# A change to a kernel

A Trainium2 kernel in raw Bass. Each change is traced through the code before it is run; then its result is given, and at the end why.

## The inputs

From the reference program:

~~~python
kernel_name = 'mk_gnn_preln_d2_gnn_r8_3ab9ff'
~~~

The reference program's inputs, by name, type and shape:

~~~text
x: float32 [12500, 64]
src: int32 [400000]
dst: int32 [400000]
edge_attr_64: float32 [400000, 64]
edge_weight: float32 [400000]
L0_gnn_W: float32 [64, 64]
L0_gnn_b: float32 [64]
L1_gnn_global_attr: float32 [512, 64]
L1_gnn_W1: float32 [192, 64]
L1_gnn_b1: float32 [64]
L1_gnn_W2: float32 [64, 64]
L1_gnn_b2: float32 [64]
L1_gnn_W3: float32 [64, 64]
L1_gnn_b3: float32 [64]
L1_gnn_g1: float32 [64]
L1_gnn_bt1: float32 [64]
L1_gnn_g2: float32 [64]
L1_gnn_bt2: float32 [64]
L1_gnn_g3: float32 [64]
L1_gnn_bt3: float32 [64]
~~~

## The kernel

This version passes the check below. Parts that the changes do not touch are left out, as marked.

~~~python
import concourse.bass as bass
from concourse import mybir
from contextlib import ExitStack
N = 12500
E = 400000
D = 64
P = 128
B = -(-N // P)
LAST = N - (B - 1) * P
NPAD = B * P
W = D + 1
T = 25
TT = E // P
CS = TT // T
ST = 5
KS = T // ST
KB = ST * B
UB = 5
HU = 7
HV = 16
HT = 15
HP = -(-TT // HT) * HT
HG = 42 * HT
HS = -(-HP // HG)
# ... lines 25 to 31 stand in the diff
NB = NT // TA
SPAN = 7
# ... lines 34 to 50 stand in the diff
GP = GB // 2
COLS = B // 2 * P
BAD = P - LAST
H0 = 4 * P
H1 = GC - H0
# ... lines 56 to 64 stand in the diff
    ds = bass.ds
    src_v = src.rearrange("(p t) -> p t", p=P)
    ea_v = ea.rearrange("(p t) d -> p (t d)", p=P)
    chunk_of = [a[0:EG].rearrange("(c t) -> c t", t=TG) for a in (src, dst, ew)]
    tile_v = [a[EG:E].rearrange("(t e) -> t e", e=P) for a in (src, dst, ew)]
# ... lines 70 to 80 left out
    with ctx:
        def sb(name, shape, dt=f32):
            return ctx.enter_context(nc.sbuf_tensor(name, shape, dt))
        def sem(name):
            return ctx.enter_context(nc.semaphore(name))
        VT = sb("VT", [P, (B + 1) * P])
        AT = sb("AT", [P, (B + 1) * P])
        Hs = sb("Hs", [P, B * D])
        S1 = sb("S1", [P, HP // 2 + 1 + UB * T * W])
# ... lines 90 to 96 left out
        EB = HP // 2 + 1
        hi_b = S1[:, 0:EB].bitcast(bf16)[:, 0:HP]
        src_i = S1[:, EB + 3 * T * W:EB + 3 * T * W + TT].bitcast(i32)
        es = S1[:, EB:EB + UB * T * W].rearrange("p (q t w) -> p q t w", q=UB, t=T)
        gat = S1[:, 0:2 * TG * D].rearrange("p (q n) -> p q n", q=2)
# ... lines 102 to 108 stand in the diff
        cmask = AT[0:HR, 12230:12230 + HC]
        dig_f = VT[0:2, DB:DB + 2 * KB].rearrange("p (k n) -> p k n", k=2)
        hots_u = [a[:, 0:HU * HG // 2].bitcast(bf16).rearrange("p (g k t) -> p g k t", k=HU, t=HT) for a in (VT, AT)]
        hots_v = [a[:, HU * HG // 2:DB].bitcast(bf16).rearrange("p (g k t) -> p g k t", k=HV, t=HT) for a in (VT, AT)]
        v_i = AT[:, DB:DB + TT].bitcast(i32)
# ... lines 114 to 148 left out
        prel = sb("prel", [P, 2, UT])
        iota_i = sb("iota_i", [P, P], i32)
        iota_f = sb("iota_f", [P, P])
        iota_b = sb("iota_b", [P, P], bf16)
        mod_i = sb("mod_i", [P, P], i32)
        pid_i = sb("pid_i", [P, 1], i32)
        pid_f = sb("pid_f", [P, 1])
        pmod_i = sb("pmod_i", [P, 1], i32)
        pmod_f = sb("pmod_f", [P, 1])
        ident = sb("ident", [P, P])
        fold = sb("fold", [P, P])
        before = sb("before", [P, P])
        before_h = sb("before_h", [P, P], f16)
        ones_h = sb("ones_h", [P, P], f16)
        ones = sb("ones", [P, P])
# ... lines 164 to 166 left out
        bases2 = sb("bases2", [P, NP])
# ... lines 168 to 177 left out
        base_w = sb("base_w", [P, 2], i32)
        bases = sb("bases", [P, 2 * RB])
        bases_i = sb("bases_i", [1, 2 * RB], i32)
        outs = sb("outs", [P, 1])
        nf_f = sb("nf_f", [1, 1])
# ... lines 183 to 210 stand in the diff
        mod_f = S1[:, EB + 2600:EB + 2600 + P]
        rt_i = S1[:, EB + 2800:EB + 2800 + 2 * HR].rearrange("p (k n) -> p k n", k=2).bitcast(i32)
        rt_f = S1[:, EB + 3050:EB + 3050 + 2 * HR].rearrange("p (k n) -> p k n", k=2)
        ct_i = S1[:, EB + 3300:EB + 3300 + HC].bitcast(i32)
# ... lines 215 to 231 left out
        bias = sb("bias", [P, 3])
        PS = ctx.enter_context(nc.psum_tensor("PS", [P, 8 * 512], f32))
        def bank(n, width, parts_n=P):
            return PS[0:parts_n, n * 512:n * 512 + width]
        A_ps = [bank(n, KH) for n in range(3)]
# ... lines 237 to 246 stand in the diff
        cntT_ps = bank(6, HU, HV * ST)
        ex_ps = bank(7, HV * ST, HU)
        tot_ps = PS[0:HU, 7 * 512 + 100:7 * 512 + 101]
        rb_ps = PS[0:HU, 7 * 512 + 102:7 * 512 + 103]
        row_ps = bank(4, (B + 1) * ST, 2)
# ... lines 252 to 256 left out
        pair_ps = [bank(n, P, W) for n in (2, 3)]
# ... lines 258 to 290 left out
        s_pt = sem("pair_tables_ready")
# ... lines 292 to 298 left out
        s_sc = [sem(f"edge_rows_scattered_{q}") for q in range(UB)]
# ... lines 300 to 312 left out
        s_bso = sem("bases_stored")
        s_bl = sem("bases_loaded")
# ... lines 315 to 323 stand in the diff
        s_Hd = sem("batch_rows_product")
        s_MT = sem("batch_rows_in_sbuf")
        s_Mp = sem("batch_rows_transposed")
        s_Ms = sem("batch_rows_transposed_in_sbuf")
        s_ro = sem("row_one_hots_ready")
        s_aw = sem("batch_product")
        s_gm = [sem("chunk_loaded_even"), sem("chunk_loaded_odd")]
        s_g = [sem("gathered_even"), sem("gathered_odd")]
        s_S = sem("chunk_one_hots_ready")
# ... lines 333 to 339 stand in the diff
        s_cs = sem("counts_stored")
        s_cl = sem("counts_loaded")
# ... lines 342 to 365 left out
        s_b1 = sem("first_bias_ready")
        s_y = sem("normed_ready")
# ... lines 368 to 374 stand in the diff
            def load_rows(c, q):
                sp.dma_start(src_c[:, q, :], src_v[:, ds(c * T, T)]).then_inc(s_es[q], 16)
                sp.dma_start(es[:, q, :, 0:D],
                             ea_v[:, ds(c * T * D, T * D)].rearrange("p (t d) -> p t d", d=D)).then_inc(s_es[q], 16)
            def load_x(to):
# ... lines 380 to 390 stand in the diff
            sp.dma_start(src_i, src_v).then_inc(s_src, 16)
            sp.wait_ge(s_zero, 1)
            sp.dma_start(units_v[E // UT:NU * P, :], zrow).then_inc(s_da, 16)
            load_x(X1)
            for n, w in enumerate((w0, w1[0:D, :], w1[D:2 * D, :], w2, w3)):
# ... lines 396 to 403 left out
            for o in (0, D):
                sp.dma_start(w1c[:, o:o + D], w1[2 * D:3 * D, :]).then_inc(s_w, 16)
# ... lines 406 to 415 stand in the diff
            sp.dma_start(dst_all, dst_chunks).then_inc(s_da, 16)
            sp.dma_start(dst_rest, dst_batches).then_inc(s_da, 16)
            hv = h_tab.rearrange("(b p) d -> p b d", p=P)
            for i in range(NG):
                sp.wait_ge(s_Hs, i + 2)
                sp.dma_start(hv[:, i * GB:(i + 1) * GB, :],
                             Hs[:, i * GC:(i + 1) * GC].rearrange("p (b d) -> p b d", d=D)).then_inc(s_Ho[i % 2], 16)
                if i == 1:
                    sp.wait_ge(s_bs, 1)
                    sp.dma_start(base_d, base_f[0:RB, :]).then_inc(s_bso, 16)
                    sp.dma_start(basei_d, base_w[0:RB, :]).then_inc(s_bso, 16)
                    sp.wait_ge(s_bso, 32)
                    sp.dma_start(bases_i[:, :], basei_d.rearrange("(o c) f -> o (c f)", o=1)).then_inc(s_bl, 16)
                    with nc.allow_non_contiguous_dma(reason="one row for all partitions"):
                        sp.dma_start(bases[:, :], base_d.rearrange("(o c) f -> o (c f)", o=1).broadcast_to([P, 2 * RB])).then_inc(s_bl, 16)
# ... lines 431 to 445 stand in the diff
            def next_unit(p, q):
                sp.wait_ge(s_pp, p - LR + 1)
# ... lines 448 to 487 left out
            for i in range(NG):
                sp.wait_ge(s_o, i + 1)
                rows = o_rows[:, i % 2, :].rearrange("p (b d) -> p b d", d=D)
                nb = GB if i < NG - 1 else GB - 1
# ... lines 492 to 496 left out
        def _(pool):
# ... lines 498 to 508 left out
            g.iota(slot_i, pattern=[[0, TA], [1, SPAN]], base=0, channel_multiplier=0).then_inc(s_iota, 1)
            def scatter(c, q):
# ... lines 511 to 513 left out
                for t in range(T):
                    pool.indirect_dma_start(
                        out=sorted_d, out_offset=bass.IndirectOffsetOnAxis(ap=sidx[:, q, t:t + 1], axis=0),
                        in_=es[:, q, t, :], in_offset=None).then_inc(s_sc[q], 16)
            def gather(c, q, rounds):
                pool.wait_ge(s_gm[q], 48 * rounds)
                pool.wait_ge(s_wp, c + 1)
                pool.sem_inc(s_pace, 1)
                for t in range(TG):
# ... lines 523 to 533 stand in the diff
                gather(2 * i, 0, i + 1)
                gather(2 * i + 1, 1, i + 1)
            gather(CA - 1, 0, CA // 2 + 1)
            pool.wait_ge(s_wa, CA + 2)
            extra = pool.value_load(nf_i[0:1, 0:1], min_val=0, max_val=CS)
# ... lines 539 to 546 left out
        def _(act):
            act.wait_ge(s_const, 1)
            def column(c, q, rounds):
                act.wait_ge(s_es[q], 32 * rounds)
                nc.scalar.activation(es[:, q, :, D], src_c[:, q, :], ACT.Identity, bias=ones[:, 0:1]).then_inc(s_col, 1)
# ... lines 552 to 554 left out
            def deviation(n, q):
                act.wait_ge(s_var, n + 1)
                nc.scalar.activation(ln_r[:, q, :], ln_v[:, q, :], ACT.Sqrt, bias=eps_t[:, :], scale=1.0 / D).then_inc(s_std, 1)
# ... lines 558 to 561 left out
            nc.scalar.copy(hi_b[:, 0:TT], hi_i).then_inc(s_hb, 1)
# ... lines 563 to 565 left out
            for i in range(NG):
                if i + 1 < NG:
                    q = (i + 1) % 2
# ... lines 569 to 574 stand in the diff
                    nc.scalar.copy(A_out[:, h * (B // 2):(h + 1) * (B // 2), k * SPAN:(k + 1) * SPAN],
                                   A_ps[(2 * k + h) % 3].rearrange("p (h d) -> p h d", d=SPAN)).then_inc(s_ke, 1)
            def batch_rows(b):
                act.wait_ge(s_Hd, b + 1)
                nc.scalar.copy(MT_sb[:, :], MT_all).then_inc(s_MT, 1)
            def batch_columns(b):
                act.wait_ge(s_Mp, b + 1)
                nc.scalar.copy(M_sb[0:RA, :], M_ps).then_inc(s_Ms, 1)
            def tiles(b, before):
                batch_rows(before)
                for k in range(TA):
                    tile_weights(b, k)
                    if k == 2:
                        batch_columns(before)
            for k in range(TA):
# ... lines 590 to 600 stand in the diff
                act.wait_ge(s_gm[q], 48 * rounds)
                act.wait_ge(s_g[q], 16 * TG * rounds)
                for t in range(TG):
# ... lines 604 to 613 stand in the diff
                for h in range(2):
                    act.wait_ge(s_z, 2 * i + h + 1)
                    nc.scalar.activation(Rl[:, i * GC + h * H0:i * GC + H0 + h * H1], Z_ps[h], ACT.Relu,
                                         bias=bias[:, 0:1]).then_inc(s_r, 1)
# ... lines 618 to 624 left out
            for n in range(3):
                if n:
                    act.wait_ge(s_wr, n)
                    for i in range(NG):
                        for h in range(2):
                            act.wait_ge(s_z, 2 * NG * n + 2 * i + h + 1)
                            nc.scalar.activation(Rl[:, i * GC + h * H0:i * GC + H0 + h * H1], Z_ps[h], ACT.Relu,
                                                 bias=bias[:, n:n + 1]).then_inc(s_r, 1)
# ... lines 633 to 635 left out
                nc.scalar.activation(sq_s[0:D, COLS - BAD:COLS], Rl[0:D, COLS - BAD:COLS], ACT.Square,
                                     bias=st[0:D, 2:3], accum_out=st[0:D, 4:5]).then_inc(s_dev, 1)
# ... lines 638 to 640 left out
        def _(dve):
            V = nc.vector
            def fence():
                V.drain()
# ... lines 645 to 657 left out
            V.drain().then_inc(s_zero, 1)
# ... lines 659 to 667 left out
            V.memset(hi_b[:, TT:HP], -1.0)
            V.memset(v_b[:, TT:HP], -1.0)
            V.tensor_copy(node_f[:, :], node_i)
            V.tensor_copy(pid_f[:, :], pid_i[:, :])
# ... lines 672 to 677 stand in the diff
            V.tensor_scalar(ident[:, :], iota_f[:, :], pid_f[:, :], None, ALU.is_equal)
# ... lines 679 to 685 stand in the diff
            V.tensor_tensor(rt_f, rt_f, slot_m[:, 0:HR].unsqueeze(1).broadcast_to([P, 2, HR]), ALU.mult)
            fence()
            V.tensor_reduce(row_u[:, :], rt_f, AX.X, ALU.add)
# ... lines 689 to 698 left out
            V.tensor_reduce(slot_of[:, :], slot_m, AX.X, ALU.add)
            V.drain().then_inc(s_const, 1)
            V.drain().then_inc(s_ap, 4)
            V.drain().then_inc(s_ke, 3)
# ... lines 703 to 709 stand in the diff
                return 2 if n % NR == NR - 1 else n % NR % 2
            def one_hots(k, n):
                V.tensor_tensor(O[:, turn(n), :].rearrange("p (b s) -> p b s", s=ST),
                                iota_r[:, :].rearrange("p (b s) -> p b s", s=ST),
                                hi_b[:, ds(k * ST, ST)].unsqueeze(1).broadcast_to([P, B, ST]),
                                ALU.is_equal).then_inc(s_O, 1)
            def rank(k, n, q, last=False, freed=None):
                j = n % KS
                fence()
                dve.wait_ge(s_L, k + 1)
                if not last:
                    V.tensor_tensor(seen[:, :], seen[:, :], O[:, turn(n), :], ALU.add)
                    one_hots(k + 1, n + 1)
                hot = O[:, turn(n), :].rearrange("p (b s) -> p s b", s=ST)
                ranks_of = rank_ps[n % NR % 2].rearrange("p (b s) -> p s b", s=ST)
                at = pos_f[:, n // KS % 2, :]
                for s in range(ST):
                    done = V.tensor_tensor_reduce(out=Xr[:, n % NR % 2, s * B:(s + 1) * B], in0=hot[:, s, :], in1=ranks_of[:, s, :],
                                                  scale=1.0, scalar=0.0, op0=ALU.mult, op1=ALU.add,
                                                  accum_out=at[:, j * ST + s:j * ST + s + 1])
                done.then_inc(s_X, 1)
                if j == KS - 1:
                    fence()
                    if freed is not None:
                        dve.wait_ge(s_sc[q], freed)
                    V.tensor_copy(sidx[:, q, :], at).then_inc(s_pos, 1)
# ... lines 736 to 742 left out
            for i in range(HS):
# ... lines 744 to 751 left out
                for v in range(HV):
                    last = V.tensor_scalar(hots_v[i % 2][:, 0:n, v, :], v_g, float(v), None, ALU.is_equal)
# ... lines 754 to 821 left out
            def normalise(n, q, xc, sq, hg):
# ... lines 823 to 827 left out
                V.scalar_tensor_tensor(out=by_block(hg), in0=by_block(xc), scalar=0.0,
                                       in1=ln_q[:, :].unsqueeze(2).broadcast_to([P, GB, D]),
                                       op0=ALU.max, op1=ALU.mult).then_inc(s_h, 1)
            def table_rows(i):
                dve.wait_ge(s_Hp, i + 1)
                V.tensor_tensor(by_block(Hs[:, i * GC:(i + 1) * GC]), by_block(V_all),
                                brow[:, :].unsqueeze(1).broadcast_to([P, GB, D]), ALU.add).then_inc(s_Hs, 1)
# ... lines 835 to 837 left out
            for i in range(NG):
# ... lines 839 to 845 stand in the diff
            table_rows(NG - 1)
            starts = orow[:, :].rearrange("p (b s) -> p b s", s=ST)[:, :, 0]
            V.tensor_tensor(nrow[:, :], starts[:, 1:B + 1], starts[:, 0:B], ALU.subtract).then_inc(s_nr, 1)
# ... lines 849 to 880 left out
            V.drain().then_inc(s_cc, 1)
# ... lines 882 to 887 left out
            V.drain().then_inc(s_pt, 1)
            dve.wait_ge(s_cum, 1)
            V.tensor_scalar(outs[:, :], small_ps[:, 6:7], 0.5, OUTSIDE, ALU.is_gt, ALU.mult)
            V.tensor_scalar(nf_f[:, :], small_ps[0:1, 6:7], 0.5, float(CS), ALU.is_gt, ALU.mult)
            V.tensor_tensor(bias[:, 0:1], small_ps[:, 1:2], vecs[:, 0:1], ALU.add).then_inc(s_b1, 1)
            fence()
# ... lines 894 to 968 stand in the diff
            V.tensor_copy(iota_ps, iota_i[:, :])
            fence()
            def chunk(c, q, rounds):
                dve.wait_ge(s_gm[q], 48 * rounds)
# ... lines 973 to 977 left out
                V.tensor_tensor(S_oh.rearrange("p (t i) -> p t i", i=P),
                                iota_ps.unsqueeze(1).broadcast_to([P, TG, P]),
                                drel[:, 0:TG].unsqueeze(2).broadcast_to([P, TG, P]), ALU.is_equal).then_inc(s_S, 1)
            def add_chunk(c):
# ... lines 982 to 985 left out
                V.drain().then_inc(s_wa, 1)
            def add_chunk_odd(c):
                to = dve.value_load(bases_i[0:1, ds(2 * c, 1)], min_val=0, max_val=N - 1)
                dve.wait_ge(s_wp, c + 3)
                a = AT[0:D, ds(to, P)]
                V.tensor_tensor(a, a, win_ps[1], ALU.add)
                V.drain().then_inc(s_wa, 1)
# ... lines 993 to 1003 stand in the diff
                a = VT[0:W, ds(to, P)]
# ... lines 1005 to 1025 stand in the diff
                (add_chunk_odd if c % 2 == 0 else add_chunk)(c - 1)
                chunk(c, c % 2, c // 2 + 1)
                if c == 2 * NL + 2:
# ... lines 1029 to 1033 left out
                    V.tensor_tensor(cnt_s[:, :], cnt_s[:, :], node_f[:, :], ALU.mult).then_inc(s_rc, 1)
# ... lines 1035 to 1110 left out
        def _(pe):
            mm = nc.tensor.matmul
            pe.wait_ge(s_const, 1)
            def transpose_h(hg):
                for j in range(GP):
                    last = nc.tensor.transpose(T_ps[j], hg[:, j * P:(j + 1) * P], ident[:, :])
                return last
            def table_product(i):
# ... lines 1119 to 1122 left out
                for j in range(GP):
                    last = mm(V_ps[j], hT1[:, 0, j * P:(j + 1) * P], Wd[:, 0, :], start=True, stop=True)
# ... lines 1125 to 1133 left out
            def rank(k, n):
                pe.wait_ge(s_X, k + (n % NR == NR - 1))
                rank_product(k + 1, n + 1)
            for i in range(HS):
                pe.wait_ge(s_hot, i + 1)
                groups = (min(HP, (i + 1) * HG) - i * HG) // HT
                for g in range(groups):
                    last = mm(cnt_ps, hots_u[i % 2][:, g, :, :].rearrange("p k t -> p (k t)"),
# ... lines 1142 to 1148 left out
            mm(tot_ps, cntT[:, :], ones[0:HV * ST, 0:1], start=True, stop=True).then_inc(s_ex, 1)
            pe.wait_ge(s_tu, 1)
            mm(rb_ps, before[0:HU, 0:HU], tot_u[:, 0:1], start=True, stop=True).then_inc(s_rb, 1)
            pe.wait_ge(s_ou, 1)
            for u in range(HU):
                w = min(HV * ST, (B + 1) * ST - u * HV * ST)
                last = mm(row_ps[:, u * HV * ST:u * HV * ST + w], pick[:, u, :], off_u[:, 0:w], start=True, stop=True)
            last.then_inc(s_ob, 1)
            pe.wait_ge(s_dig, 1)
            rank_product(0, 0)
            for n in range(2 * KS):
                rank(n, n)
# ... lines 1161 to 1167 stand in the diff
            mm(st_ps[:, 1:2], nrow[:, :], ones[0:1, 0:1], start=True, stop=True).then_inc(s_st, 1)
            pe.wait_ge(s_cn, 1)
            mm(cum_ps, before[0:B, 0:B], stf[:, 3:4], start=True, stop=True).then_inc(s_cu, 1)
            pe.wait_ge(s_cc, 1)
            mm(beta_ps, ones[0:B, :], c1, start=True, stop=True)
            mm(dup_ps, ones[0:B, :], c2, start=True, stop=True).then_inc(s_bp2, 1)
# ... lines 1174 to 1184 stand in the diff
                mm(M_ps, MT_sb[:, :], fold[:, 0:D], start=True, stop=True).then_inc(s_Mp, 1)
            def batch_sum(b):
                pe.wait_ge(s_ro, b + 1)
                pe.wait_ge(s_Ms, b + 1)
                mm(aw_ps, M_sb[0:RA, :], roh[0:RA, :], start=True, stop=True).then_inc(s_aw, 1)
            def tiles(b, before=None):
                for k in range(TA):
                    pe.wait_ge(s_kh, TA * b + k + 1)
                    for h in range(2):
                        pe.wait_ge(s_ke, 2 * (TA * b + k) + h + 1)
                        for n in range(3):
                            last = mm(A_ps[(2 * k + h) % 3], wlo[:, k % 2, n, :], khot[:, k % 2, h * KH:(h + 1) * KH],
                                      start=(n == 0), stop=(n == 2))
                        last.then_inc(s_ap, 1)
                    if before is not None and k == 1:
                        batch_columns(before)
                    if before is not None and k == 5:
                        batch_sum(before)
            def batch_rows(b, h0, h1):
                if h0 == 0:
                    pe.wait_ge(s_ke, 2 * TA * b + 2 * TA + 3)
                for h in range(h0, h1):
# ... lines 1207 to 1234 stand in the diff
            def window(c, q):
                pe.wait_ge(s_S, c + 1)
                pe.wait_ge(s_mw, c + 1)
                pe.wait_ge(s_wa, c + 1)
                for t in range(TG):
# ... lines 1240 to 1260 stand in the diff
            with pe.If(extra > 0), pe.Fori(0, extra) as i:
                with pe.Fori(0, B) as j:
                    pe.wait_ge(s_fs, i * B + j + 1)
                    for t in range(T):
                        last = mm(f_ps, xgat[:, t * D:(t + 1) * D], Sx[:, t * P:(t + 1) * P], start=(t == 0), stop=(t == T - 1))
                    last.then_inc(s_fm, 1)
            pe.wait_ge(s_rest, 1)
            def node_sums(i):
                for b in range(GB):
                    last = nc.tensor.transpose(V_all[:, b * D:(b + 1) * D], AT[0:D, (i * GB + b) * P:(i * GB + b + 1) * P],
                                               ident[0:D, 0:D])
                last.then_inc(s_at2, 1)
# ... lines 1273 to 1325 left out
~~~

## The check

Each version is built for the chip and then run in the instruction-level simulator with its race detector on. The run must end, and the outputs must be finite and agree with the reference within bounds. A version can fail by a data race, a semaphore race, a deadlock, NaN or inf, wrong values, a read of memory that it has not written, or a refusal by the build. The simulator fills memory that was never written with NaN and refuses most reads of bytes that still belong to an earlier tile.

## Change 1, to the kernel above

~~~diff
--- before.py
+++ after.py
@@ -25,7 +25,7 @@
 HR = HU * HT
 HC = HV * HT
 TG = 17
-CA = 79
+CA = 61
 EG = CA * P * TG
 TA = 18
 NT = (E - EG) // P
@@ -34,17 +34,19 @@
 KEY = SPAN * B
 KH = KEY // 2
 RA = TA * SPAN
-BI = 4
-NI = CS // UB - 1
+BI = 5
+NI = CS // UB - 2
+TB = BI * TA
 NR = UB * KS
 RB = max(CA, NB)
 UNIT = 1024
 UT = UNIT // P
 NU = -(-E // UNIT)
-NP = 500
-LR = 4
-NL = 31
-PPC = (NP - LR) // (2 * NL)
+NL = 27
+LR = 6
+PPC = 9
+NP = 2 * NL * PPC + LR
+PR = 4
 NG = 7
 GB = B // NG
 GC = GB * D
@@ -56,9 +58,9 @@
 OUTSIDE = 16384.0
 EPS = 1e-5
 assert HU * HV >= B and HT % ST == 0
-assert CS * T == TT and TT * P == E and EG + NB * TA * P == E and RA <= P and NB == BI * NI + 3
-assert UB * (NI + 1) == CS and NP - LR + 1 >= NU + B - 1 and 2 * NL < CA and NP == 2 * NL * PPC + LR
-assert 2 * PPC % LR == 0 and CA % 2 == 1
+assert CS * T == TT and TT * P == E and EG + NB * TA * P == E and RA <= P and NB == BI * NI + 1 and TB <= P
+assert UB * (NI + 2) == CS and UB == BI and NP - LR + 2 >= NU + B - 1 and 2 * NL + 6 < CA
+assert 2 * PPC % LR == 0 and CA % 2 == 1 and PPC % 2 == 1
 def gnn_kernel(nc, x, src, dst, ea, ew, w0, b0, gattr, w1, b1, w2, b2, w3, b3, g1, bt1, g2, bt2, g3, bt3, out):
     f32, bf16, f16, i32 = mybir.dt.float32, mybir.dt.bfloat16, mybir.dt.float16, mybir.dt.int32
     ALU, ACT, AX = mybir.AluOpType, mybir.ActivationFunctionType, mybir.AxisListType
@@ -102,7 +104,7 @@
         S_oh = S1[:, 2 * TG * D:2 * TG * D + TG * P]
         LB = 2 * TG * D + TG * P
         ld = S1[:, LB:LB + LR * UT * W].rearrange("p (q t w) -> p q t w", q=LR, t=UT)
-        poh = S1[:, LB + LR * UT * W:LB + LR * UT * W + 2 * UNIT].rearrange("p (q n) -> p q n", q=2)
+        poh = Hs[:, 0:PR * UNIT].rearrange("p (q n) -> p q n", q=PR)
         xgat = S1[:, 0:T * D]
         Sx = S1[:, T * D:T * D + T * P]
         iotap_f = AT[0:B, 11726:11726 + NP]
@@ -183,28 +185,32 @@
         nf_i = sb("nf_i", [1, 1], i32)
         node_f = sb("node_f", [P, B])
         cnt_s = sb("cnt_s", [P, B])
-        arow_i = sb("arow_i", [TA, 2, 3, P], i32)
-        ahl_i = sb("ahl_i", [TA, 2, P], i32)
-        arow = sb("arow", [TA, 3, P])
-        abase_i = sb("abase_i", [TA, 1], i32)
-        abase = sb("abase", [TA, 1])
-        acol = sb("acol", [P, 3 * TA])
-        aw_b = sb("aw_b", [P, 3, TA], bf16)
-        aw_f = sb("aw_f", [P, 3, TA])
+        arow_i = sb("arow_i", [TB, 3, P], i32)
+        ahl_i = sb("ahl_i", [TB, 2, P], i32)
+        arow = sb("arow", [TB, 5, P])
+        aw_b = sb("aw_b", [TB, P], bf16)
+        abase_i = sb("abase_i", [TB, 1], i32)
+        abase = sb("abase", [TB, 1])
+        abatch = sb("abatch", [TB, BI])
+        batch_of = sb("batch_of", [TB, BI])
+        acol = sb("acol", [P, 2 * TB])
+        pj_i = sb("pj_i", [P, 1], i32)
+        pj_f = sb("pj_f", [P, 2])
+        nprel = sb("nprel", [P, 2, UT])
         khot = sb("khot", [P, 2, KEY], bf16)
         wlo = sb("wlo", [P, 2, 3, P], bf16)
         iota_k = sb("iota_k", [P, KEY], f16)
-        rown = sb("rown", [P, 1])
+        rown = sb("rown", [P, BI])
         roh = sb("roh", [P, P])
         MT_sb = sb("MT_sb", [P, RA])
         M_sb = sb("M_sb", [P, D])
-        tile_of = sb("tile_of", [TA, RA])
+        tile_of = sb("tile_of", [TB, RA])
         slot_of = sb("slot_of", [P, 1])
         iotak_i = S1[:, EB:EB + KEY].bitcast(i32)
         iotar_i = S1[:, EB + 700:EB + 700 + KB].bitcast(i32)
         iotap_i = S1[:, EB + 1200:EB + 1200 + NP].bitcast(i32)
         node_i = S1[:, EB + 1700:EB + 1700 + B].bitcast(i32)
-        tio_i = S1[0:TA, EB + 1800:EB + 1800 + RA].bitcast(i32)
+        tio_i = S1[0:TB, EB + 1800:EB + 1800 + RA].bitcast(i32)
         slot_i = S1[:, EB + 2000:EB + 2000 + RA].bitcast(i32)
         slot_f = S1[:, EB + 2200:EB + 2200 + RA]
         slot_m = S1[:, EB + 2400:EB + 2400 + RA]
@@ -237,10 +243,10 @@
         rank_ps = [bank(4, KB), bank(7, KB)]
         MT_ps = [PS[n * D:(n + 1) * D, 5 * 512:5 * 512 + RA] for n in range(2)]
         MT_all = bank(5, RA)
-        small_ps = bank(6, 16)
-        M_ps = PS[0:RA, 6 * 512 + 64:6 * 512 + 128]
-        aT_ps = PS[:, 6 * 512 + 384:6 * 512 + 384 + 3 * TA]
-        ab_ps = PS[0:RA, 6 * 512 + 440:6 * 512 + 441]
+        small_ps = PS[:, 3 * 512 + 448:3 * 512 + 464]
+        M_ps = PS[0:RA, 3 * 512 + 128:3 * 512 + 192]
+        aT_ps = bank(6, 5 * TB).rearrange("p (n t) -> p n t", t=TB)
+        ab_ps = PS[0:RA, 6 * 512 + 5 * TB:6 * 512 + 5 * TB + BI]
         aw_ps = bank(3, P, D)
         iota_ps = bank(4, P)
         cnt_ps = bank(5, HC, HR)
@@ -315,9 +321,9 @@
         s_nw = sem("spans_checked")
         s_cum = sem("checks_summed")
         s_acc0 = sem("sums_cleared")
-        s_al = [sem("batch_loaded_even"), sem("batch_loaded_odd")]
+        s_al = sem("batches_loaded")
         s_ak = sem("batch_keys_ready")
-        s_at = sem("batch_transposed")
+        s_at = sem("batch_keys_transposed")
         s_kh = sem("key_one_hots_ready")
         s_ap = sem("tile_weights_product")
         s_ke = sem("tile_weights_in_sbuf")
@@ -333,7 +339,8 @@
         s_wp = sem("chunk_product")
         s_wa = sem("chunk_added")
         s_ld = [sem(f"unit_loaded_{q}") for q in range(LR)]
-        s_oh = sem("pair_one_hots_ready")
+        s_oh = sem("even_pair_one_hots_ready")
+        s_oha = sem("odd_pair_one_hots_ready")
         s_pp = sem("pair_product")
         s_pa = sem("pair_added")
         s_vt = sem("edge_sums_ready")
@@ -368,7 +375,7 @@
         s_yT = sem("normed_transposed")
         s_o = sem("out_rows_ready")
         s_out = [sem("out_stored_even"), sem("out_stored_odd")]
-        cuts = [2 * KS + (NR - 2 * KS) * i // NG for i in range(NG + 1)]
+        cuts = [2 * KS + (2 * NR - 2 * KS) * i // NG for i in range(NG + 1)]
         block = ctx.enter_context(nc.Block())
         @block.sync
         def _(sp):
@@ -380,11 +387,11 @@
                 sp.dma_start(to[:, 0:(B - 1) * D].rearrange("p (b d) -> p b d", d=D),
                              x[0:(B - 1) * P, :].rearrange("(b p) d -> p b d", p=P)).then_inc(s_in, 16)
                 sp.dma_start(to[0:LAST, (B - 1) * D:B * D], x[(B - 1) * P:N, :]).then_inc(s_in, 16)
-            def load_batch(b, q):
-                sp.wait_ge(s_ak, b - 1)
+            def load_batches(g, b, nb):
+                sp.wait_ge(s_ak, g)
                 for n in range(3):
-                    a = tile_v[n][ds(b * TA, TA), :]
-                    sp.dma_start(arow_i[:, q, n, :], a.bitcast(i32) if n == 2 else a).then_inc(s_al[q], 16)
+                    a = tile_v[n][ds(b * TA, nb * TA), :]
+                    sp.dma_start(arow_i[0:nb * TA, n, :], a.bitcast(i32) if n == 2 else a).then_inc(s_al, 16)
             def load_chunk(c, q):
                 for to, a in zip((gsrc_i, gdst_i, gew), chunk_of):
                     sp.dma_start(to[:, q, 0:TG], a[ds(c * P, P), :]).then_inc(s_gm[q], 16)
@@ -406,10 +413,9 @@
             sp.dma_start(brow[:, :], b0.rearrange("(o d) -> o d", o=1).broadcast_to([P, D])).then_inc(s_w, 16)
             load_chunk(0, 0)
             load_chunk(1, 1)
-            for b in range(2):
-                for n in range(3):
-                    a = tile_v[n][b * TA:(b + 1) * TA, :]
-                    sp.dma_start(arow_i[:, b, n, :], a.bitcast(i32) if n == 2 else a).then_inc(s_al[b], 16)
+            for n in range(3):
+                a = tile_v[n][0:TA, :]
+                sp.dma_start(arow_i[0:TA, n, :], a.bitcast(i32) if n == 2 else a).then_inc(s_al, 16)
             sp.wait_ge(s_vb, 1)
             for q in range(UB):
                 load_rows(q, q)
@@ -431,15 +437,19 @@
             def refill(c, q, rounds):
                 sp.wait_ge(s_sc[q], 16 * T * rounds)
                 load_rows(c, q)
-            with sp.Fori(0, NI) as i:
+            for q in range(UB):
+                refill(UB + q, q, 1)
+            load_batches(1, 1, BI)
+            with sp.Fori(0, NI - 1) as i:
+                load_batches(i + 2, BI * i + BI + 1, BI)
                 for j in range(BI):
-                    load_batch(BI * i + 2 + j, j % 2)
-                    refill(UB * i + UB + j, j, i + 1)
-                refill(UB * i + UB + BI, BI, i + 1)
-            load_batch(NB - 1, (NB - 1) % 2)
+                    refill(UB * i + 2 * UB + j, j, i + 2)
+            load_batches(NI + 1, NB - BI, BI)
+            for j in range(BI):
+                refill(UB * NI + UB + j, j, NI + 1)
             sp.wait_ge(s_pt, 1)
             for q in range(UB):
-                sp.wait_ge(s_sc[q], 16 * T * (NI + 1))
+                sp.wait_ge(s_sc[q], 16 * T * (NI + 2))
             def load_unit(p, q):
                 r = sp.value_load(tau_i[0:1, ds(p, 1)], min_val=0, max_val=(NU - 1) * P)
                 sp.dma_start(ld[:, q, :, :].rearrange("p t w -> p (t w)"), units_v[ds(r, P), :]).then_inc(s_ld[q], 16)
@@ -523,11 +533,11 @@
                     pool.indirect_dma_start(
                         out=gat[:, q, t * D:(t + 1) * D], out_offset=None, in_=h_tab,
                         in_offset=bass.IndirectOffsetOnAxis(ap=gsrc_i[:, q, t:t + 1], axis=0)).then_inc(s_g[q], 16)
-            with pool.Fori(0, NI + 1) as i:
+            with pool.Fori(0, NI + 2) as i:
                 for q in range(UB):
                     scatter(UB * i + q, q)
-            pool.wait_ge(s_sc[0], 16 * T * (NI + 1))
-            pool.wait_ge(s_sc[1], 16 * T * (NI + 1))
+            pool.wait_ge(s_sc[0], 16 * T * (NI + 2))
+            pool.wait_ge(s_sc[1], 16 * T * (NI + 2))
             pool.wait_ge(s_Ho[0], 16 * 4)
             pool.wait_ge(s_Ho[1], 16 * 3)
             with pool.Fori(0, CA // 2) as i:
@@ -569,6 +579,8 @@
                     square(i + 1, xc1[:, q, :], sq1[:, q, :])
                 deviation(i, i % 2)
                 transposed_h(i, hT1[:, 0, :])
+                if 0 < i <= UB:
+                    column(UB + i - 1, i - 1, 2)
             def tile_weights(b, k):
                 for h in range(2):
                     act.wait_ge(s_ap, 2 * (TA * b + k) + h + 5)
@@ -590,11 +602,8 @@
                 tile_weights(0, k)
             with act.Fori(0, NI) as i:
                 for j in range(BI):
-                    column(UB * i + UB + j, j, i + 2)
+                    column(UB * i + 2 * UB + j, j, i + 3)
                     tiles(BI * i + j + 1, BI * i + j)
-                column(UB * i + UB + BI, BI, i + 2)
-            tiles(NB - 2, NB - 3)
-            tiles(NB - 1, NB - 2)
             batch_rows(NB - 1)
             batch_columns(NB - 1)
             def weigh(c, q, rounds):
@@ -604,10 +613,29 @@
                     rows = gat[:, q, t * D:(t + 1) * D]
                     last = nc.scalar.activation(rows, rows, ACT.Copy, scale=gew[:, q, t:t + 1])
                 last.then_inc(s_mw, 1)
-            with act.Fori(0, CA // 2) as i:
-                weigh(2 * i, 0, i + 1)
-                weigh(2 * i + 1, 1, i + 1)
-            weigh(CA - 1, 0, CA // 2 + 1)
+            def odd_pair(p, j, rounds):
+                q = j % LR
+                act.wait_ge(s_ld[q], 16 * rounds)
+                nc.scalar.activation(nprel[:, j // 2 % 2, :], ld[:, q, :, D], ACT.Identity, bias=bases2[:, ds(p, 1)], scale=-1.0)
+                nc.scalar.drain()
+                act.wait_ge(s_pa, p)
+                for t in range(UT):
+                    nc.scalar.activation(poh[:, j % PR, t * P:(t + 1) * P], iota_f[:, :], ACT.Abs,
+                                         bias=nprel[:, j // 2 % 2, t:t + 1])
+                nc.scalar.drain()
+                nc.scalar.activation(poh[:, j % PR, :], poh[:, j % PR, :], ACT.Relu, bias=ones[:, 0:1],
+                                     scale=-1.0).then_inc(s_oha, 1)
+            act.wait_ge(s_pt, 1)
+            weigh(0, 0, 1)
+            with act.Fori(0, NL) as i:
+                for j in range(0, 2 * PPC, 2):
+                    odd_pair(2 * PPC * i + j + 1, j + 1, 2 * PPC // LR * i + (j + 1) // LR + 1)
+                    if j == PPC - 1:
+                        weigh(2 * i + 1, 1, i + 1)
+                weigh(2 * i + 2, 0, i + 2)
+            odd_pair(2 * PPC * NL + 1, 1, 2 * PPC // LR * NL + 1)
+            for c in range(2 * NL + 1, CA):
+                weigh(c, c % 2, c // 2 + 1)
             act.wait_ge(s_b1, 1)
             def first_layer(i, q):
                 transposed_h(i + NG, hT2[:, 0, :])
@@ -672,6 +700,15 @@
             V.tensor_copy(slot_f, slot_i)
             V.tensor_single_scalar(mod_i[:, :], iota_i[:, :], D - 1, ALU.bitwise_and)
             V.tensor_single_scalar(pmod_i[:, :], pid_i[:, :], D - 1, ALU.bitwise_and)
+            V.tensor_scalar(pj_i[:, :], pid_i[:, :], 57, None, ALU.mult)
+            fence()
+            V.tensor_single_scalar(pj_i[:, :], pj_i[:, :], 10, ALU.arith_shift_right)
+            fence()
+            V.tensor_copy(pj_f[:, 0:1], pj_i[:, :])
+            fence()
+            V.scalar_tensor_tensor(out=pj_f[:, 1:2], in0=pj_f[:, 0:1], scalar=-float(TA), in1=pid_f[:, :],
+                                   op0=ALU.mult, op1=ALU.add)
+            V.tensor_scalar(batch_of[:, :], iota_f[0:TB, 0:BI], pj_f[0:TB, 0:1], None, ALU.is_equal)
             fence()
             V.tensor_copy(mod_f, mod_i[:, :])
             V.tensor_copy(pmod_f[:, :], pmod_i[:, :])
@@ -679,7 +716,7 @@
             V.tensor_scalar(before[:, :], iota_f[:, :], pid_f[:, :], None, ALU.is_gt)
             V.tensor_scalar(before_h[:, :], iota_f[:, :], pid_f[:, :], None, ALU.is_gt)
             V.tensor_scalar(digit_w[:, :], ones[0:2, :], pid_f[0:2, :], None, ALU.mult)
-            V.tensor_scalar(tile_of[:, :], tio_i, pid_f[0:TA, :], None, ALU.is_equal)
+            V.tensor_scalar(tile_of[:, :], tio_i, pj_f[0:TB, 1:2], None, ALU.is_equal)
             V.tensor_scalar(slot_m, iota_f[:, 0:RA], pid_f[:, :], None, ALU.is_equal)
             fence()
             V.tensor_copy(pick[:, :, :], ident[0:HU, 0:HU].unsqueeze(2).broadcast_to([HU, HU, 2]))
@@ -703,7 +740,7 @@
             V.drain().then_inc(s_Hs, 1)
             V.drain().then_inc(s_wp, 2)
             V.drain().then_inc(s_wa, 2)
-            V.drain().then_inc(s_pa, 2)
+            V.drain().then_inc(s_pa, 3)
             V.drain().then_inc(s_fok, 1)
             V.drain().then_inc(s_fm, 1)
             def turn(n):
@@ -839,7 +876,7 @@
                 if i + 1 < NG:
                     mean_and_centre(X1[:, (i + 1) * GC:(i + 2) * GC], xc1[:, (i + 1) % 2, :])
                 for n in range(cuts[i], cuts[i + 1]):
-                    rank(n, n, n // KS)
+                    rank(n, n % NR, n % NR // KS, freed=16 * T if n >= NR else None)
                 normalise(i, i % 2, xc1[:, i % 2, :], sq1[:, i % 2, :], hg1[:, i % 2, :])
                 if i:
                     table_rows(i - 1)
@@ -894,75 +931,70 @@
             V.tensor_copy(nf_i[:, :], nf_f[:, :])
             V.memset(AT[0:D, :], 0.0)
             dve.wait_ge(s_bl, 32)
-            def keys(b, q, rounds):
-                dve.wait_ge(s_al[q], 48 * rounds)
-                V.tensor_reduce(abase_i[:, :], arow_i[:, q, 1, :], AX.X, ALU.min)
-                V.tensor_single_scalar(ahl_i[:, 0, :], arow_i[:, q, 0, :], 7, ALU.arith_shift_right)
-                V.tensor_single_scalar(ahl_i[:, 1, :], arow_i[:, q, 0, :], P - 1, ALU.bitwise_and)
-                V.tensor_copy(arow[:, 0, :], arow_i[:, q, 1, :])
-                V.tensor_copy(arow[:, 2, :], arow_i[:, q, 2, :].bitcast(f32))
-                fence()
-                V.tensor_copy(abase[:, :], abase_i[:, :])
-                V.tensor_copy(arow[:, 1, :], ahl_i[:, 1, :])
-                fence()
-                V.tensor_scalar(arow[:, 0, :], arow[:, 0, :], abase[:, :], outs[0:TA, :], ALU.subtract, ALU.add)
-                fence()
-                V.scalar_tensor_tensor(out=arow[:, 0, :], in0=ahl_i[:, 0, :], scalar=float(SPAN), in1=arow[:, 0, :],
-                                       op0=ALU.mult, op1=ALU.add).then_inc(s_ak, 1)
-            def columns(b):
-                dve.wait_ge(s_at, b + 1)
-                V.tensor_copy(acol[:, :], aT_ps)
-                V.tensor_tensor(rown[0:RA, :], ab_ps, slot_of[0:RA, :], ALU.add)
-                fence()
-                w = acol[:, 2 * TA:3 * TA]
-                V.tensor_scalar(rown[0:RA, :], rown[0:RA, :], bases[0:RA, ds(2 * b + 1, 1)], None, ALU.subtract)
-                V.tensor_copy(aw_b[:, 0, :], w)
-                fence()
-                V.tensor_copy(aw_f[:, 0, :], aw_b[:, 0, :])
-                fence()
-                V.tensor_tensor(w, w, aw_f[:, 0, :], ALU.subtract)
-                fence()
-                V.tensor_copy(aw_b[:, 1, :], w)
-                fence()
-                V.tensor_copy(aw_f[:, 1, :], aw_b[:, 1, :])
-                fence()
-                V.tensor_tensor(aw_f[:, 2, :], w, aw_f[:, 1, :], ALU.subtract)
+            def keys(g, nt):
+                dve.wait_ge(s_al, 48 * g + 48)
+                V.tensor_reduce(abase_i[0:nt, :], arow_i[0:nt, 1, :], AX.X, ALU.min)
+                V.tensor_single_scalar(ahl_i[0:nt, 0, :], arow_i[0:nt, 0, :], 7, ALU.arith_shift_right)
+                V.tensor_single_scalar(ahl_i[0:nt, 1, :], arow_i[0:nt, 0, :], P - 1, ALU.bitwise_and)
+                V.tensor_copy(arow[0:nt, 0, :], arow_i[0:nt, 1, :])
+                w = arow_i[0:nt, 2, :].bitcast(f32)
+                V.tensor_copy(aw_b[0:nt, :], w)
+                fence()
+                V.tensor_copy(abase[0:nt, :], abase_i[0:nt, :])
+                V.tensor_copy(arow[0:nt, 1, :], ahl_i[0:nt, 1, :])
+                V.tensor_copy(arow[0:nt, 2, :], aw_b[0:nt, :])
+                fence()
+                V.tensor_scalar(arow[0:nt, 0, :], arow[0:nt, 0, :], abase[0:nt, :], outs[0:nt, :], ALU.subtract, ALU.add)
+                V.tensor_scalar(abatch[0:nt, :], batch_of[0:nt, :], abase[0:nt, :], None, ALU.mult)
+                V.tensor_tensor(arow[0:nt, 3, :], w, arow[0:nt, 2, :], ALU.subtract)
+                fence()
+                V.scalar_tensor_tensor(out=arow[0:nt, 0, :], in0=ahl_i[0:nt, 0, :], scalar=float(SPAN), in1=arow[0:nt, 0, :],
+                                       op0=ALU.mult, op1=ALU.add)
+                V.tensor_copy(aw_b[0:nt, :], arow[0:nt, 3, :])
+                fence()
+                V.tensor_copy(arow[0:nt, 4, :], aw_b[0:nt, :])
+                fence()
+                V.tensor_tensor(arow[0:nt, 3, :], arow[0:nt, 3, :], arow[0:nt, 4, :], ALU.subtract).then_inc(s_ak, 1)
+            def columns(g, b, nb):
+                dve.wait_ge(s_at, g + 1)
+                V.tensor_copy(acol[:, :].rearrange("p (n t) -> p n t", t=TB)[:, :, 0:nb * TA], aT_ps[:, 0:2, 0:nb * TA])
+                V.tensor_scalar(rown[0:RA, 0:nb], ab_ps[:, 0:nb], slot_of[0:RA, :], None, ALU.add)
+                fence()
+                V.tensor_tensor(rown[0:RA, 0:nb], rown[0:RA, 0:nb],
+                                bases[0:RA, :].rearrange("p (c f) -> p f c", f=2)[:, 1, ds(b, nb)], ALU.subtract)
                 fence()
             def add_batch(b):
                 to = dve.value_load(bases_i[0:1, ds(2 * b + 1, 1)], min_val=0, max_val=N - 1)
                 dve.wait_ge(s_aw, b + 1)
                 a = AT[0:D, ds(to, P)]
                 V.tensor_tensor(a, a, aw_ps, ALU.add)
-            def tiles(b, before=None):
+            def tiles(b, j, before=None):
                 for k in range(TA):
+                    t = j * TA + k
                     dve.wait_ge(s_ap, 2 * (TA * b + k) + 2)
-                    V.tensor_scalar(khot[:, k % 2, :], iota_k[:, :], acol[:, k:k + 1], None, ALU.is_equal)
-                    for n in range(3):
-                        last = V.tensor_scalar(wlo[:, k % 2, n, :], iota_b[:, :], acol[:, TA + k:TA + k + 1],
-                                               aw_f[:, n, k:k + 1], ALU.is_equal, ALU.mult)
-                    last.then_inc(s_kh, 1)
+                    V.tensor_scalar(khot[:, k % 2, :], iota_k[:, :], acol[:, t:t + 1], None, ALU.is_equal)
+                    V.scalar_tensor_tensor(out=wlo[:, k % 2, :, :], in0=iota_b[:, :].unsqueeze(1).broadcast_to([P, 3, P]),
+                                           scalar=acol[:, TB + t:TB + t + 1], in1=aT_ps[:, 2:5, t:t + 1].broadcast_to([P, 3, P]),
+                                           op0=ALU.is_equal, op1=ALU.mult).then_inc(s_kh, 1)
                     if k == 9:
                         if before is not None:
                             add_batch(before)
-                        V.tensor_scalar(roh[0:RA, :], iota_f[0:RA, :], rown[0:RA, :], None, ALU.is_equal).then_inc(s_ro, 1)
-            keys(0, 0, 1)
-            columns(0)
-            tiles(0)
-            steps = [NR * j // BI for j in range(BI + 1)]
+                        V.tensor_scalar(roh[0:RA, :], iota_f[0:RA, :], rown[0:RA, j:j + 1], None, ALU.is_equal).then_inc(s_ro, 1)
+            keys(0, TA)
+            columns(0, 0, 1)
+            tiles(0, 0)
+            keys(1, TB)
             with dve.Fori(0, NI) as i:
-                k = NR * i + NR
+                k = NR * i + 2 * NR
                 for j in range(BI):
                     b = BI * i + j + 1
-                    keys(b, (j + 1) % 2, 2 * i + (j + 1) // 2 + 1)
-                    for n in range(steps[j], steps[j + 1]):
-                        rank(k + n, n, n // KS, freed=16 * T * i + 16 * T)
-                        if n == steps[j]:
-                            columns(b)
-                    tiles(b, b - 1)
-            for b in (NB - 2, NB - 1):
-                keys(b, b % 2, b // 2 + 1)
-                columns(b)
-                tiles(b, b - 1)
+                    if j == 2:
+                        keys(i + 2, TB)
+                    for n in range(KS * j, KS * (j + 1)):
+                        rank(k + n, n, n // KS, freed=16 * T * i + 32 * T)
+                        if n == 0:
+                            columns(i + 1, b, BI)
+                    tiles(b, j, b - 1)
             add_batch(NB - 1)
             dve.wait_ge(s_Hd, NB)
             V.memset(VT[0:W, :], 0.0)
@@ -993,11 +1025,11 @@
             def pair(p, j, rounds):
                 q = j % LR
                 dve.wait_ge(s_ld[q], 16 * rounds)
-                V.tensor_scalar(prel[:, j % 2, :], ld[:, q, :, D], bases2[:, ds(p, 1)], None, ALU.subtract)
-                fence()
-                V.tensor_tensor(poh[:, j % 2, :].rearrange("p (t i) -> p t i", i=P),
+                V.tensor_scalar(prel[:, j // 2 % 2, :], ld[:, q, :, D], bases2[:, ds(p, 1)], None, ALU.subtract)
+                fence()
+                V.tensor_tensor(poh[:, j % PR, :].rearrange("p (t i) -> p t i", i=P),
                                 iota_ps.unsqueeze(1).broadcast_to([P, UT, P]),
-                                prel[:, j % 2, :].unsqueeze(2).broadcast_to([P, UT, P]), ALU.is_equal).then_inc(s_oh, 1)
+                                prel[:, j // 2 % 2, :].unsqueeze(2).broadcast_to([P, UT, P]), ALU.is_equal).then_inc(s_oh, 1)
             def add_pair(p, j):
                 to = dve.value_load(beta_i[0:1, ds(p, 1)], min_val=0, max_val=NPAD)
                 dve.wait_ge(s_pp, p + 1)
@@ -1005,21 +1037,23 @@
                 V.tensor_tensor(a, a, pair_ps[j % 2], ALU.add)
                 V.drain().then_inc(s_pa, 1)
             for q in range(UB):
-                dve.wait_ge(s_sc[q], 16 * T * (NI + 1))
+                dve.wait_ge(s_sc[q], 16 * T * (NI + 2))
             chunk(0, 0, 1)
             pair(0, 0, 1)
             with dve.Fori(0, NL) as i:
                 p0 = 2 * PPC * i
                 for j in range(2 * PPC):
-                    pair(p0 + j + 1, j + 1, 2 * PPC // LR * i + (j + 1) // LR + 1)
+                    if j % 2:
+                        pair(p0 + j + 1, j + 1, 2 * PPC // LR * i + (j + 1) // LR + 1)
                     add_pair(p0 + j, j)
                     if j == PPC - 1:
                         add_chunk(2 * i)
                         chunk(2 * i + 1, 1, i + 1)
                 add_chunk_odd(2 * i + 1)
                 chunk(2 * i + 2, 0, i + 2)
-            add_pair(NP - LR, NP - LR)
-            for q in range(1, LR):
+            add_pair(NP - LR, 0)
+            add_pair(NP - LR + 1, 1)
+            for q in range(2, LR):
                 dve.wait_ge(s_ld[q], 16 * NP // LR)
             V.drain().then_inc(s_vt, 1)
             for c in range(2 * NL + 1, CA):
@@ -1161,7 +1195,7 @@
             pe.wait_ge(s_w, 16 * 33)
             for i in range(NG):
                 for n in range(cuts[i], cuts[i + 1]):
-                    rank(n, n)
+                    rank(n, n % NR)
                 table_product(i)
             pe.wait_ge(s_nr, 1)
             mm(st_ps[:, 0:1], orow[:, :].rearrange("p (b s) -> p b s", s=ST)[:, 0:B, 0], ones[0:1, 0:1], start=True, stop=True)
@@ -1174,11 +1208,12 @@
             pe.wait_ge(s_nw, 1)
             mm(small_ps[:, 6:7], ones[:, :], badf[:, 3:4], start=True, stop=True)
             mm(small_ps[:, 1:2], w1c[:, :], gcol[:, :], start=True, stop=True).then_inc(s_cum, 1)
-            def transposed(b):
-                pe.wait_ge(s_ak, b + 1)
-                mm(ab_ps, tile_of[:, :], abase[:, :], start=True, stop=True)
-                for n in range(3):
-                    last = nc.tensor.transpose(aT_ps[:, n * TA:(n + 1) * TA], arow[:, n, :], ident[0:TA, 0:TA])
+            def transposed(g, nb):
+                nt = nb * TA
+                pe.wait_ge(s_ak, g + 1)
+                mm(ab_ps[:, 0:nb], tile_of[0:nt, :], abatch[0:nt, 0:nb], start=True, stop=True)
+                for n in range(5):
+                    last = nc.tensor.transpose(aT_ps[:, n, 0:nt], arow[0:nt, n, :], ident[0:nt, 0:nt])
                 last.then_inc(s_at, 1)
             def batch_columns(b):
                 pe.wait_ge(s_MT, b + 1)
@@ -1207,28 +1242,22 @@
                     last = mm(MT_ps[h % 2], Hs[:, h * D:(h + 1) * D], A[:, h * RA:(h + 1) * RA], start=(h < 2), stop=(h >= B - 2))
                 if h1 == B:
                     last.then_inc(s_Hd, 1)
-            def rows_and_ranks(b, after, k, n0, n1, last=False):
-                at = [B * j // (n1 - n0 + 1) for j in range(n1 - n0 + 2)]
-                for j in range(n1 - n0):
+            def rows_and_ranks(b, k, n0, group=None):
+                at = [B * j // (KS + 1) for j in range(KS + 2)]
+                for j in range(KS):
                     batch_rows(b, at[j], at[j + 1])
-                    if j == 0:
-                        transposed(after)
+                    if j == 0 and group is not None:
+                        transposed(group, BI)
                     rank(k + n0 + j, n0 + j)
-                batch_rows(b, at[n1 - n0], B)
-            transposed(0)
+                batch_rows(b, at[KS], B)
+            transposed(0, 1)
             tiles(0)
-            steps = [NR * j // BI for j in range(BI + 1)]
             with pe.Fori(0, NI) as i:
-                k = NR * i + NR
+                k = NR * i + 2 * NR
                 for j in range(BI):
                     b = BI * i + j
-                    rows_and_ranks(b, b + 1, k, steps[j], steps[j + 1])
+                    rows_and_ranks(b, k, KS * j, i + 1 if j == 0 else None)
                     tiles(b + 1, b)
-            for b in (NB - 3, NB - 2):
-                batch_rows(b, 0, 12)
-                transposed(b + 1)
-                batch_rows(b, 12, B)
-                tiles(b + 1, b)
             batch_rows(NB - 1, 0, B)
             batch_columns(NB - 1)
             batch_sum(NB - 1)
@@ -1240,21 +1269,22 @@
                     last = mm(win_ps[q], gat[:, q, t * D:(t + 1) * D], S_oh[:, t * P:(t + 1) * P],
                               start=(t == 0), stop=(t == TG - 1))
                 last.then_inc(s_wp, 1)
-            def pair(p, j):
-                pe.wait_ge(s_oh, p + 1)
-                pe.wait_ge(s_pa, p + 1)
+            def pair(p, j, made):
+                pe.wait_ge(s_oha if j % 2 else s_oh, made)
+                pe.wait_ge(s_pa, p + 2)
                 for t in range(UT):
-                    last = mm(pair_ps[j % 2], ld[:, j % LR, t, :], poh[:, j % 2, t * P:(t + 1) * P],
+                    last = mm(pair_ps[j % 2], ld[:, j % LR, t, :], poh[:, j % PR, t * P:(t + 1) * P],
                               start=(t == 0), stop=(t == UT - 1))
                 last.then_inc(s_pp, 1)
             window(0, 0)
-            pair(0, 0)
+            pair(0, 0, 1)
             with pe.Fori(0, NL) as i:
                 for j in range(2 * PPC):
-                    pair(2 * PPC * i + j + 1, j + 1)
+                    pair(2 * PPC * i + j + 1, j + 1, PPC * i + (j + 1) // 2 + 1)
                     if j == PPC - 1:
                         window(2 * i + 1, 1)
                 window(2 * i + 2, 0)
+            pair(2 * PPC * NL + 1, 1, PPC * NL + 1)
             for c in range(2 * NL + 1, CA):
                 window(c, c % 2)
             extra = pe.value_load(nf_i[0:1, 0:1], min_val=0, max_val=CS)
~~~

### Trace

1. Hunks in order, no judgement.
- Constants: CA 61, BI 5, NI `CS // UB - 2`, TB, NL 27, LR 6, PPC 9, NP, PR 4; asserts.
- `poh` moves from S1 to Hs, four slots.
- Batch buffers become TB rows wide; `pj_*`, `batch_of`, `abatch`, `nprel` are new; `aw_f` goes.
- PSUM: `small_ps` and `M_ps` to bank 3, `aT_ps`/`ab_ps` fill bank 6.
- Semaphores: one `s_al`; new `s_oha`. `cuts` now runs to 2*NR.
- SP: `load_batches`, a refill round before the Fori, shorter Fori, waits of `NI + 2`.
- Pool: `NI + 2` scatter rounds.
- ACT: `column(UB + i - 1, i - 1, 2)` inside the table loop; Fori columns at `i + 3`; `odd_pair`.
- DVE: setup of pj, `s_pa` seed 3, `rank(n, n % NR, ..., freed=...)`, grouped `keys`/`columns`, new `tiles`, pairs split.
- PE: `rank(n, n % NR)`, grouped `transposed`, `rows_and_ranks`, `pair(p, j, made)`.

2. Constants. EG = 61*128*17 = 132736; E-EG = 267264, NT = 2088, NB = 116. NI = 23, BI*NI+1 = 116. TB = 90. NP = 2*27*9+6 = 492; NP-LR+2 = 488 and NU+B-1 = 391+97 = 488. 2*NL+6 = 60 < 61. 18 % 6 = 0, 9 is odd. The asserts hold.

3. Does `ld` still fit S1? EB = 1568, S1 has 1568+8125 = 9693 words. LB = 2176+2176 = 4352, plus 6*8*65 = 3120 gives 7472. It fits. `poh` takes 4096 of the 6272 words of Hs. `iotap_f` ends at 11726+492 = 12218, below `cmask` at 12230.

4. Space. `arow_i` loses 1536 bytes per partition, `arow` gains 1024, `acol` 504, `aw_b` 148, `bases` and `bases_i` 136 each, `aw_f` frees 216. Net growth is a few hundred bytes; the total cannot be formed from the printed lines.

5. Can Hs be overwritten while PE still reads it as `lhsT`? ACT reaches `odd_pair` after `batch_rows(NB - 1)`, which waits `s_Hd >= NB`; DVE has `dve.wait_ge(s_Hd, NB)`. For the h_tab stores that read Hs, ACT passes `weigh(0, 0, 1)`, hence `s_g[0]`, hence Pool's `s_Ho` waits. DVE reaches `pair(0, 0, 1)` through `s_ld[0]`, a later DMA of the same SP queue; the Trainium skill's DMA page says a completed later descriptor of one engine queue implies that earlier ones have finished reading. This is weaker than an explicit wait and stays a small doubt.

6. Bank 3: `M_ps`, then `aw_ps`, in one bank. PE writes `M_ps` at k == 1, ACT copies it and raises `s_Ms`, `batch_sum` waits `s_Ms`, DVE reads `aw_ps` at k == 9 after `s_aw`. The next `M_ps` write lies behind `s_kh` values raised after that read. No two engines meet there. Some earlier users of bank 3 stand in lines left out.

7. Bank 6: DVE now reads `aT_ps[:, 2:5, t:t + 1]` during all of `tiles`. PE rewrites it in `transposed(i + 1)` at j = 0, after its own `tiles(5i)` waited `s_kh` for the last tile of batch 5i. The reads are finished by then, and `columns` waits `s_at`. 5*90+5 = 455 columns fit the bank. The `scalar_tensor_tensor` has one PSUM tensor input, which is legal.

8. Batches: g = 0 covers b = 0, g = 1 covers 1..5, g = i+2 covers 5i+6 onward; i = 21 gives g = 23, b = 111..115, the last rows. g = 24 reloads 111..115, is keyed at i = 22, and is never used. `s_al` reaches 48*(g+1) only after group g, since each load waits `s_ak >= g`. The counts agree.

9. The ranks of the second round run in the table loop. `cuts` = 10, 15, 21, 27, 32, 38, 44, 50. From n = 25, `freed=16 * T` = 400 is consulted at the end of a group of 5, n = 29, in iteration i = 3. It needs the first-round scatters on Pool only, so this wait by itself can be met.

10. The added ACT lines: in iteration i of the table loop, after `transposed_h(i, hT1[:, 0, :])`, comes `column(UB + i - 1, i - 1, 2)`. At i = 1 this is `column(5, 0, 2)`, whose first line is `act.wait_ge(s_es[q], 32 * rounds)`, so `s_es[0] >= 64`. Who supplies 64? `load_rows` gives 2*16 = 32 per call. `for q in range(UB): load_rows(q, q)` before the stores gives 32. The second 32 comes from `refill(UB + q, q, 1)`.

11. Where is that refill in SP's program? It stands after `for i in range(NG): sp.wait_ge(s_Hs, i + 2)`, at the indentation of the function body. The printed lines run on without a gap from that loop into the hunk at old line 431. SP therefore has to pass `s_Hs >= 8` (i = 6) first.

12. Who raises `s_Hs` to 8? One from the setup drain, and one from each `table_rows(i)`, i = 0..6. DVE calls `table_rows(i - 1)` in iteration i, after `normalise(i, ...)`. Thus `s_Hs = 3` needs `table_rows(1)`, in DVE's iteration 2, and `table_rows` waits `s_Hp >= i + 1`.

13. What does that need of ACT? `table_product(i)` on PE reads `hT1[:, 0, ...]`, filled by ACT's `transposed_h(i, hT1[:, 0, :])`. For i = 2 that call, and `deviation(2, 0)` before it, stand behind `column(5, 0, 2)` of iteration 1 on ACT's in-order stream. The exact waits inside `normalise` and `table_product` are left out, but each h block has to come from ACT before its product.

14. The cycle: ACT at `column(5, 0, 2)` waits for `s_es[0] = 64`; SP has not issued the refill, being held at `s_Hs >= 4` for i = 2 at the latest; `table_rows(2)` needs PE's `table_product(2)`; that needs ACT's `transposed_h(2)`. Could another line raise `s_es[0]`? All printed increments are in `load_rows`, and the steady loop's `column(..., i + 3)` paired with `refill(..., i + 2)` confirms 32 per round, so a wait for 64 is truly for the second load. Could the scatter side release SP? `s_sc` plays no part before the refill line is reached.

15. The remaining places, briefly. `s_pa` seeded 3: PE pair p waits p+2, so pair_ps reuse needs `add_pair(p - 2)`, 3+(p-1) = p+2. ACT's `s_pa >= p` covers slot reuse at distance 4. `s_oh` for even p = 2m needs m+1; at j+1 = 18, `PPC * i + 9 + 1` agrees.

16. Weighing. The stop in steps 10 to 14 holds on every schedule and comes early, in the second trip of the table loop, before batches or pairs run. The doubts of steps 5 and 6 concern later code or unseen lines. The forecast is a deadlock with ACT on `s_es[0]`, SP on `s_Hs`, and PE and DVE starved behind ACT.

Verdict before the run: it deadlocks (chance of passing: 4 in 100).

### Result

The version deadlocked.

~~~text
DeadlockException: Deadlock detected!
simulate(): machine quiescent with 32 timeline(s) still parked — deadlock:
  core 0 I-115: parked on SemWait { wait: SyncWait { sync_type: semaphore, id: 154, ant_name: Some("h_table_rows_in_sbuf"), wait_mode: sem_ge_imm, wait_value: Some(3), wait_reg: None }, receive_overhead_ns: 0 }
  core 0 I-1596: parked on SemWait { wait: SyncWait { sync_type: semaphore, id: 134, ant_name: Some("edge_rows_loaded_0"), wait_mode: sem_ge_imm, wait_value: Some(64), wait_reg: None }, receive_overhead_ns: 8 }
  core 0 I-3925: parked on SemWait { wait: SyncWait { sync_type: semaphore, id: 149, ant_name: Some("deviation_ready"), wait_mode: sem_ge_imm, wait_value: Some(3), wait_reg: None }, receive_overhead_ns: 7 }
[cut]
~~~

## Trying a fix

Steps 10 to 14 found this fault. Here `edge_rows_loaded_0` at 64 is ACT in `column(5, 0, 2)`, `h_table_rows_in_sbuf` at 3 is SP at store i = 1, and `deviation_ready` at 3 is likely DVE in `normalise(2, ...)`. The message is cut. The second loads must precede the stores. Step 15 also misses a slip: slot `j % PR` has period 4, a trip has 18 pairs, so pairs 17 and 19 share slot 1.

~~~diff
--- before.py
+++ after.py
@@ -422,4 +422,9 @@
             sp.dma_start(dst_all, dst_chunks).then_inc(s_da, 16)
             sp.dma_start(dst_rest, dst_batches).then_inc(s_da, 16)
+            def refill(c, q, rounds):
+                sp.wait_ge(s_sc[q], 16 * T * rounds)
+                load_rows(c, q)
+            for q in range(UB):
+                refill(UB + q, q, 1)
             hv = h_tab.rearrange("(b p) d -> p b d", p=P)
             for i in range(NG):
@@ -435,9 +440,4 @@
                     with nc.allow_non_contiguous_dma(reason="one row for all partitions"):
                         sp.dma_start(bases[:, :], base_d.rearrange("(o c) f -> o (c f)", o=1).broadcast_to([P, 2 * RB])).then_inc(s_bl, 16)
-            def refill(c, q, rounds):
-                sp.wait_ge(s_sc[q], 16 * T * rounds)
-                load_rows(c, q)
-            for q in range(UB):
-                refill(UB + q, q, 1)
             load_batches(1, 1, BI)
             with sp.Fori(0, NI - 1) as i:
@@ -619,5 +619,5 @@
                 nc.scalar.activation(nprel[:, j // 2 % 2, :], ld[:, q, :, D], ACT.Identity, bias=bases2[:, ds(p, 1)], scale=-1.0)
                 nc.scalar.drain()
-                act.wait_ge(s_pa, p)
+                act.wait_ge(s_pa, p + 2 if j == 1 else p)
                 for t in range(UT):
                     nc.scalar.activation(poh[:, j % PR, t * P:(t + 1) * P], iota_f[:, :], ACT.Abs,
~~~

The five refills now wait only for first-round scatters. The last needs rank 24, which DVE runs in trip 2, while ACT needs that refill in trip 5, so no cycle remains. At `j == 1` the count `p + 2`, over a seed of 3, means pair p - 2 was added, so slot 1 is free; the first trip passes on the seed. The remaining risks are the ring-only order of the `Hs` stores before `pair(0, 0, 1)` and lines left out. Chance of passing: 66 in 100.

The patched version passed the check.

The pass confirms that the deadlock is gone. The patch cures it but adds more order than needed: "must precede the stores" is false, since each refill has only to be issued before the store whose `s_Hs` count needs it. Store 0 needs none of them, yet now waits for the first scatters of all five slots. The `p + 2` wait was not tested alone. The reading of `deviation_ready` rests on left-out lines. The patched version was not run on a chip.

## Why change 1 failed

The deciding rule comes from the code: each stream is in order, and the only supplier of the count stands behind a wait that the blocked stream has to feed. Before the change, ACT asked for second-round columns only after its table loop, so SP could finish the stores first. A chip would hang too, since no other printed line raises these semaphores; the Trainium skill's hang page lists unsatisfiable waits as a cause. Not run on a chip.

The second slip follows another rule: a wait that allows a reuse distance of 4 protects a slot only if the slot is never reused sooner. No run reported that race.

The trace in hindsight. The forecast was right, and steps 10 to 14 decided it. SP parks at 3, i = 1, which lies within the bound of step 14. Steps 12 and 13 rested on left-out waits in `normalise`; the message's `deviation_ready` at 3 supports them.

Step 15 is false in "covers slot reuse at distance 4", because the distance shrinks to 2 between trips: for pair 19, `s_pa >= 19` over a seed of 3 shows only adds 0 to 15 done, so pair 17 may be unread. The failing run stopped before it. The patched version closed it beforehand, so no run shows it. Step 5's doubt about the `Hs` stores drew no report in the patched version, whose order there still rests on the rings.

To carry over. When a wait for a later round of a buffer is moved earlier on one engine, find the increment that meets it and check that its issuer can reach it without passing a wait that needs work which the moved engine does only after the moved wait. Work that the engine has done before that wait may be needed freely. When slots are indexed by a loop-local counter, test the reuse distance across the trip boundary.
